# A change to a kernel

A Trainium2 kernel in raw Bass. Each change is traced through the code before it is run; then its result is given, and at the end why.

## The inputs

From the reference program:

~~~python
kernel_name = 'mk_prb_d1_jaxref_r8_cccf64'
_drawn_inputs = setup_inputs
def setup_inputs(seed: int=0):
    np.random.seed(seed)
    _w = jnp.asarray
    def _L0_attn_setup():
        import jax, jax.numpy as jnp
        import numpy as np
        HIDDEN = 256
        NUM_HEADS = 16
        Q_A_RANK = 192
        KV_A_RANK = 64
        Q_NOPE = 128
        Q_ROPE = 64
        Q_HEAD = Q_NOPE + Q_ROPE
        V_HEAD = 128
        K_PE = Q_ROPE
        ROPE_THETA = 10000.0
        ROPE_SCALE = 1.0
        EPS = 1e-06
        def rms_norm(x, w):
            var = jnp.mean(jnp.square(x), axis=-1, keepdims=True)
            return x * jax.lax.rsqrt(var + EPS) * w
        def rotate_half(x):
            x1, x2 = jnp.split(x, 2, axis=-1)
            return jnp.concatenate([-x2, x1], axis=-1)
        def apply_rotary(x, cos, sin):
            return x * cos + rotate_half(x) * sin
        key = jax.random.key(seed)
        ks = jax.random.split(key, 9)
        def init(k, shape):
            fan_in = shape[0]
            return (jax.random.normal(k, shape, dtype=jnp.float32) / np.sqrt(fan_in)).astype(jnp.float32)
        B, S = (2, 256)
        return {'h': jax.random.normal(ks[0], (B, S, HIDDEN), dtype=jnp.float32), 'w_q_a': init(ks[1], (HIDDEN, Q_A_RANK)), 'g_q_a': jnp.ones((Q_A_RANK,), dtype=jnp.float32), 'w_q_b': init(ks[2], (Q_A_RANK, NUM_HEADS * Q_HEAD)), 'w_kv_a': init(ks[3], (HIDDEN, KV_A_RANK + K_PE)), 'g_kv_a': jnp.ones((KV_A_RANK,), dtype=jnp.float32), 'w_kv_b': init(ks[4], (KV_A_RANK, NUM_HEADS * (Q_NOPE + V_HEAD))), 'w_o': init(ks[5], (NUM_HEADS * V_HEAD, HIDDEN))}
    _L0_attn_in = _L0_attn_setup()
    def _L0_ffn_setup():
        import jax, jax.numpy as jnp
        import numpy as np
        B, S, H = (2, 128, 256)
        E, K, F = (64, 8, 96)
        CAP = 64
        key = jax.random.key(seed)
        k1, k2, k3, k4, k5 = jax.random.split(key, 5)
        scale_h = 1.0 / np.sqrt(H)
        scale_f = 1.0 / np.sqrt(F)
        return {'hidden_states': jax.random.normal(k1, (B, S, H), jnp.float32), 'router_w': jax.random.normal(k2, (E, H), jnp.float32) * scale_h, 'w_gate': jax.random.normal(k3, (E, H, F), jnp.float32) * scale_h, 'w_up': jax.random.normal(k4, (E, H, F), jnp.float32) * scale_h, 'w_down': jax.random.normal(k5, (E, F, H), jnp.float32) * scale_f}
    _L0_ffn_in = _L0_ffn_setup()
    _d = {'L0_attn_h': _L0_attn_in['h'], 'L0_attn_w_q_a': _L0_attn_in['w_q_a'], 'L0_attn_g_q_a': _L0_attn_in['g_q_a'], 'L0_attn_w_q_b': _L0_attn_in['w_q_b'], 'L0_attn_w_kv_a': _L0_attn_in['w_kv_a'], 'L0_attn_g_kv_a': _L0_attn_in['g_kv_a'], 'L0_attn_w_kv_b': _L0_attn_in['w_kv_b'], 'L0_attn_w_o': _L0_attn_in['w_o'], 'L0_ffn_router_w': _L0_ffn_in['router_w'], 'L0_ffn_w_gate': _L0_ffn_in['w_gate'], 'L0_ffn_w_up': _L0_ffn_in['w_up'], 'L0_ffn_w_down': _L0_ffn_in['w_down']}
    _x0 = _d['L0_attn_h']
    _d['L0_attn_h'] = jax.random.normal(jax.random.fold_in(jax.random.key(seed), 1), (4, 512, 256), dtype=_x0.dtype)
    del _x0
    return _d
def setup_inputs(seed=0):
    import zlib
    import numpy as np
    out = dict(_drawn_inputs(seed))
    spreads = {'L0_attn_g_q_a': (1.0, 0.2), 'L0_attn_g_kv_a': (1.0, 0.2)}
    factors = {}
    for name, (base, spread) in spreads.items():
        noise = np.random.default_rng([zlib.crc32(name.encode()), seed]).standard_normal(out[name].shape)
        drawn = base * np.exp(spread * noise) if base else spread * noise
        out[name] = jnp.asarray(drawn.astype(out[name].dtype))
    for name, factor in factors.items():
        out[name] = (out[name] * factor).astype(out[name].dtype)
    return out
~~~

## The kernel

This version passes the check below. Parts that the changes do not touch are left out, as marked.

~~~python
from contextlib import ExitStack
import concourse.bass as bass
from concourse import mybir
ALU = mybir.AluOpType
ACT = mybir.ActivationFunctionType
AX = mybir.AxisListType
F32 = mybir.dt.float32
F16 = mybir.dt.float16
BF16 = mybir.dt.bfloat16
U32 = mybir.dt.uint32
P = 128
B, S, H = 4, 512, 256
T = B * S
NH, NOPE, ROPE, VD = 16, 128, 64, 128
RQ, RK = 192, 64
E, TOPK, F, CAP = 64, 8, 96, 64
NB = T // P
QB = S // P
HP = NH // 2
NC = H // P
# ... lines 21 to 35 stand in the diff
    pos = np.arange(S, dtype=np.float32)
    inv = (1.0 / np.float32(10000.0) ** (np.arange(0, ROPE, 2, dtype=np.float32) / np.float32(ROPE))).astype(np.float32)
    ang = (pos[:, None] * inv[None, :]).astype(np.float32)
    cos, sin = np.cos(ang).astype(np.float32), np.sin(ang).astype(np.float32)
    for i in range(QB):
        rows = slice(i * P, (i + 1) * P)
        c[:, C_COS + i * 64:C_COS + (i + 1) * 64] = np.concatenate([cos[rows], cos[rows]], 1)
# ... lines 43 to 60 stand in the diff
            return ctx.enter_context(nc.sbuf_tensor(name, shape, dt))
        def sem(name):
            return ctx.enter_context(nc.semaphore(name))
        qreg = sb("queries", [P, B * HP * 2 * 2 * S], F16)
        Q = qreg[:, :].rearrange("p (b h s l q) -> p b h s l q", b=B, h=HP, s=2, l=2)
        KT = sb("keys_t", [P, 2, T], F16)
        V = sb("values", [P, NB, RK], F32)
        WVO = sb("w_values_out", [P, 2, HP, H], F16)
        cst = sb("constants", [P, C_MASK], F32)
# ... lines 70 to 77 stand in the diff
        def room(n):
            a = early[:, at[0]:at[0] + n]
            at[0] += n
            return a
        xnT = room(NC * T).rearrange("p (c t) -> p c t", c=NC)
        x_sb = room(NB * H).rearrange("p (j n) -> p j n", n=H)
        WQ0 = room(NH * RQ).rearrange("p (h n) -> p h n", h=NH)
        WQ1 = room(NH * RQ).rearrange("p (h n) -> p h n", h=NH)
        WKV = room(NH * 256).rearrange("p (h n) -> p h n", h=NH)
        WO = room(NH * H).rearrange("p (h n) -> p h n", h=NH)
# ... lines 88 to 94 stand in the diff
        ssq, rv, rsd, rr, rt = (room(2 * NB).rearrange("p (a j) -> p a j", a=2) for _ in range(5))
        gq = room(2)
# ... lines 97 to 115 stand in the diff
            at[0] += n
            return a
        WC0 = lot(2 * NH * P // 2).bitcast(F16).rearrange("p (l n) -> p l n", l=2)
        WC1 = lot(NH * P // 2).bitcast(F16)
# ... lines 120 to 139 stand in the diff
        WD = []
        for _ in range(4):
            WGU.append(lot(2 * 2 * NC * F).rearrange("p (e g n) -> p e g n", e=2, g=2))
            WD.append(lot(2 * H).rearrange("p (e n) -> p e n", e=2))
        at[0] = 0
        MA, MB, XR, OUT = ([lot(H) for _ in range(4)] for _ in range(4))
        nmax = small[:, 0:8].rearrange("p (g s) -> p g s", s=2)
        sums = small[:, 8:16].rearrange("p (g s) -> p g s", s=2)
        rinv = small[:, 16:24].rearrange("p (g s) -> p g s", s=2)
# ... lines 149 to 155 stand in the diff
        s_kss, s_rv, s_rsd, s_rr, s_qan = (sem(n) for n in ("s_kss", "s_rv", "s_rsd", "s_rr", "s_qan"))
        s_cb, s_wt, s_wte, s_cmb, s_vo = (sem(n) for n in ("s_cb", "s_wt", "s_wte", "s_cmb", "s_vo"))
        s_hic, s_loc, s_hivo, s_lovo, s_pehi, s_pelo = (
            sem(n) for n in ("s_hic", "s_loc", "s_hivo", "s_lovo", "s_pehi", "s_pelo"))
        s_warm = sem("s_warm")
# ... lines 161 to 168 stand in the diff
        s_nrm = [sem(f"s_nrm{s}") for s in range(2)]
        s_pt = [sem(f"s_pt{s}") for s in range(2)]
        s_pte = [sem(f"s_pte{s}") for s in range(2)]
# ... lines 172 to 179 stand in the diff
        def unit(u):
            return u // QB, IORDER[u % QB]
        def heads(a, n=NH):
            return a.rearrange("p (h n) -> p h n", h=n)
        def after(eng, semaphore, value):
            if not isinstance(value, int) or value > 0:
                eng.wait_ge(semaphore, value)
        def one(i):
            return bass.ds(i, 1)
        @block.sync
        def _(sp):
            sp.dma_start(cst[:, :], consts[:, 0:C_MASK]).then_inc(s_cst, 16)
            sp.dma_start(late_c, consts[:, C_MASK:C_W]).then_inc(s_cst, 16)
            for g in range(QB):
                sp.dma_start(x_sb[:, 4 * g:4 * g + 4, :], x_d[:, 4 * g:4 * g + 4, :]).then_inc(s_x[g], 16)
            sp.dma_start(WQ0.rearrange("p h n -> p (h n)"), w_q_b[0:P, :]).then_inc(s_whead, 16)
# ... lines 196 to 214 stand in the diff
                                 w[bass.ds(p * 2, 2), :, :].rearrange("e (p c) f -> p e (c f)", c=NC))\
# ... lines 216 to 234 stand in the diff
            refill(0, False)
            with sp.Fori(1, HP - 1) as hp:
                refill(hp, False)
            refill(HP - 1, True)
            sp.wait_ge(s_add, 16 * PAIRS)
            sp.wait_ge(s_pv, UNITS * HP)
            moe_v = [moe_d[a * MROWS:a * MROWS + T, :].rearrange("(j p) n -> p j n", p=P) for a in range(2)]
            def load_base(n, j):
                sp.dma_start(XR[n], x_d[:, one(j), :].rearrange("p a n -> p (a n)")).then_inc(s_bl[n], 16)
                for dst, a in ((MA, 0), (MB, 1)):
                    sp.dma_start(dst[n], moe_v[a][:, one(j), :].rearrange("p a n -> p (a n)")).then_inc(s_bl[n], 16)
            def store(n, j):
                sp.wait_ge(s_o, j + 1)
                sp.dma_start(out_d[:, one(j), :].rearrange("p a n -> p (a n)"), OUT[n]).then_inc(s_out[n], 16)
# ... lines 249 to 254 left out
            for n in range(4):
                store(n, (B - 1) * 4 + n)
            for n in range(4):
                sp.wait_ge(s_out[n], 16 * B)
# ... lines 259 to 270 stand in the diff
            pool.wait_ge(s_a, NB)
            pool.tensor_tensor(ROPA.rearrange("p (b i) n -> p b i n", i=QB), kpe, cosk, ALU.mult).then_inc(s_ropk, 1)
            for n in range(2):
                o = 32 * n
                pool.tensor_tensor(ROPB.rearrange("p (b i) n -> p b i n", i=QB)[:, :, :, o:o + 32],
                                   kpe[:, :, :, 32 - o:64 - o], sink[:, :, :, o:o + 32], ALU.mult).then_inc(s_ropk, 1)
# ... lines 277 to 296 stand in the diff
                pool.wait_ge(s_rin, g + 1)
                meet(u % 4)
                for s in range(2):
                    t = PR[u % 4][:, s, 0:nk]
# ... lines 301 to 318 stand in the diff
            with pool.Fori(1, HP - 1) as hp:
                step(hp, False)
            step(HP - 1, True)
            def base(n, b):
                pool.wait_ge(s_bl[n], b * 48 + 48)
                pool.tensor_tensor(XR[n], XR[n], MA[n], ALU.add).then_inc(s_base, 1)
                pool.wait_ge(s_base, (b * 4 + n) * 2 + 1)
                pool.tensor_tensor(XR[n], XR[n], MB[n], ALU.add).then_inc(s_base, 1)
# ... lines 327 to 330 left out
        def _(act):
            act.dma_start(rt_row[0:E, :], router_w).then_inc(s_wa, 16)
# ... lines 333 to 338 left out
            act.dma_start(gq[:, 0:1], g_q_a[0:P].unsqueeze(1)).then_inc(s_g, 16)
            act.dma_start(gq[0:RQ - P, 1:2], g_q_a[P:RQ].unsqueeze(1)).then_inc(s_g, 16)
            act.dma_start(gkv, g_kv_a.unsqueeze(0).broadcast_to([P, RK])).then_inc(s_g, 16)
# ... lines 342 to 348 left out
            def xt_out(g):
                for c in range(NC):
                    act.wait_ge(s_xt, g * NC + c + 1)
                    act.activation(xnT[:, c, g * S:(g + 1) * S], bank[:, c, :], ACT.Copy).then_inc(s_xte, 1)
            def first_out(j):
                act.wait_ge(s_a, j + 1)
                act.activation(AL[:, j, :], bank[:, 2 + j % 2, 0:A_W], ACT.Copy).then_inc(s_al, 1)
# ... lines 356 to 363 left out
                for n in range(4):
                    first_out(4 * g + n)
            act.wait_ge(s_rv, 2)
# ... lines 367 to 373 stand in the diff
            act.activation(heads(WC1)[0:64, :, 64:P], WQ1[0:64, :, NOPE:RQ], ACT.Copy,
                           scale=gs[0:64, 1:2]).then_inc(s_pehi, 1)
            for hd in range(NH + 1):
                if hd < NH:
# ... lines 378 to 380 left out
                    act.activation(WT[hd % 2], bank[:, 4 + hd % 2, 0:320], ACT.Copy).then_inc(s_wte, 1)
                if hd >= 2 and hd % 2 == 0:
                    act.wait_ge(s_vo, hd)
                    n = hd // 2 - 1
                    act.activation(WVO[:, 0, n, :], bank[:, (2 + n) % 4, 0:H], ACT.Copy).then_inc(s_hivo, 1)
# ... lines 386 to 393 left out
            act.activation(KR[:, :, 0:RK], V[:, :, :], ACT.Copy).then_inc(s_kr, 1)
            for g in range(QB):
                act.wait_ge(s_kt, g + 1)
                act.activation(KT[:, 0, g * S:(g + 1) * S], bank[:, g % 2, :], ACT.Copy).then_inc(s_khi, 1)
            for g in range(QB):
                for c in range(2):
                    n = 2 * g + c
                    act.wait_ge(s_qa, n + 1)
                    act.activation(QA[:, 2 * c, g * S:(g + 1) * S], bank[:, 2 + n % 2, :], ACT.Copy).then_inc(s_qahi, 1)
            def nope(g, m):
                act.wait_ge(s_ropa, g + 1)
                act.activation(QR[m % 2][:, :, 0:64], bank[:, m % 4, :].rearrange("p (h n) -> p h n", h=4)[:, :, 0:64],
                               ACT.Copy).then_inc(s_nope, 1)
            def q_high(g, b, m):
                act.wait_ge(s_qt, g + 1)
                n, cols = m % 4, slice((m // 4) * P, (m // 4 + 1) * P)
                act.activation(Q[:, one(b), 2 * n:2 * n + 2, :, 0, cols].rearrange("p a h s q -> p (a h s) q"),
                               bank[:, 4 + n, :].rearrange("p (h q) -> p h q", h=4), ACT.Copy).then_inc(s_qhi, 1)
# ... lines 412 to 416 left out
                    q_high(g, b, m)
            act.wait_ge(s_moe0, 16)
# ... lines 419 to 424 stand in the diff
            def exps(g, u):
                _, i = unit(u % UNITS)
                nk = (i + 1) * P
                act.wait_ge(s_max, g + 1)
# ... lines 429 to 432 left out
            def pt_out(g, u):
                _, i = unit(u % UNITS)
                nk = (i + 1) * P
                act.wait_ge(s_pt[1], g + 1)
                act.activation(PT[u % 2][:, 1, 0:nk], bank[:, 5, 0:nk], ACT.Copy).then_inc(s_pte[1], 1)
            def o_high(g, hp, u):
                b, i = unit(u)
                act.wait_ge(s_pv, g + 1)
                act.activation(Q[:, b, one(hp), 0, 0, i * P:(i + 1) * P].rearrange("p a q -> p (a q)"),
                               bank[:, 6, 0:P], ACT.Copy).then_inc(s_ohi, 1)
            def experts(g, hp, u):
                q, f = u // 4, u % 4
                p = hp * 4 + q
                if f == 0:
                    act.wait_ge(s_f, g + 1)
                    act.activation(XBT.rearrange("p c n -> p (c n)"), bank[:, 7, 0:H], ACT.Copy).then_inc(s_xbt, 1)
                if f == 1:
                    act.wait_ge(s_f, g + 1)
                    act.activation(EG, bank[:, 7, 0:F], ACT.Exp, scale=-1.0).then_inc(s_eg, 1)
                if f == 2:
                    act.wait_ge(s_f, g + 1)
                    act.activation(HMT[0:F, :], bank[0:F, 7, 0:P], ACT.Copy).then_inc(s_hmt, 1)
            act.wait_ge(s_qt, 4 * NB)
# ... lines 456 to 474 left out
        def _(dve):
            step = [0]
            def link(ins):
                step[0] += 1
                ins.then_inc(s_dv, 1)
                dve.wait_ge(s_dv, step[0])
# ... lines 481 to 488 stand in the diff
                    ins = dve.bn_stats(bn6[:, j, :], x_sb[:, j, :])
                link(ins)
# ... lines 491 to 501 left out
            for g in range(QB):
                dve.wait_ge(s_sd, g + 1)
                a = slice(4 * g, 4 * g + 4)
                link(rsqrt(rs[:, a], sd[:, a], ve[:, a], nt[:, a]))
                for j in range(4 * g, 4 * g + 4):
# ... lines 507 to 513 stand in the diff
            for j in range(NB):
                dve.wait_ge(s_al, j + 1)
# ... lines 516 to 520 left out
            dve.wait_ge(s_ssq, NB)
            dve.tensor_scalar(rv[:, 0, :], ssq[:, 0, :], 1.0 / RQ, RMS_EPS, ALU.mult, ALU.add).then_inc(s_rv, 1)
            dve.tensor_scalar(rv[:, 1, :], ssq[:, 1, :], 1.0 / RK, RMS_EPS, ALU.mult, ALU.add).then_inc(s_rv, 1)
            for j in range(NB):
# ... lines 525 to 536 stand in the diff
            dve.wait_ge(s_rr, 1)
            for j in range(NB):
# ... lines 539 to 559 stand in the diff
            link(dve.scalar_tensor_tensor(out=den[:, 2, :], in0=den[:, 0, :], scalar=1e-20, in1=den[:, 1, :],
                                          op0=ALU.mult, op1=ALU.add))
            dve.reciprocal(den[:, 0, :], den[:, 2, :]).then_inc(s_den, 1)
# ... lines 563 to 566 left out
            low_scaled(heads(WC0[:, 1, :])[:, :, 64:P], WQ0[:, :, NOPE:RQ], gs[:, 0:1],
                       heads(WC0[:, 0, :])[:, :, 64:P]).then_inc(s_pelo, 1)
            low_scaled(heads(WC1)[64:P, :, 64:P], WQ1[0:64, :, NOPE:RQ], gs[0:64, 1:2],
                       heads(WC1)[0:64, :, 64:P]).then_inc(s_pelo, 1)
            for n in range(HP):
# ... lines 572 to 574 left out
                if n % 4 == 3:
# ... lines 576 to 578 left out
                    low_scaled(heads(WC0[:, 1, :])[:, a, 0:64], heads(bank[:, 6, :], 8), gs[:, 0:1],
                               heads(WC0[:, 0, :])[:, a, 0:64]).then_inc(s_loc, 1)
                    low_scaled(heads(WC1)[64:P, a, 0:64], heads(bank[0:64, 7, :], 8), gs[0:64, 1:2],
                               heads(WC1)[0:64, a, 0:64]).then_inc(s_loc, 1)
            for g in range(QB):
                dve.wait_ge(s_khi, g + 1)
                cols = slice(g * S, (g + 1) * S)
                dve.tensor_tensor(KT[:, 1, cols], bank[:, g % 2, :], KT[:, 0, cols], ALU.subtract).then_inc(s_klo, 1)
            for g in range(QB):
                for c in range(2):
# ... lines 589 to 591 left out
                    dve.tensor_tensor(QA[:, 2 * c + 1, cols], bank[:, 2 + n % 2, :], QA[:, 2 * c, cols],
                                      ALU.subtract).then_inc(s_qalo, 1)
            def rotate(g, m):
                i = (m // 4) % QB
                pe = heads(bank[:, m % 4, :], 4)[:, :, 64:P]
                qr, tmp = QR[m % 2], RT[m % 2]
# ... lines 598 to 600 left out
                dve.wait_ge(s_proj, g + 1)
                after(dve, s_qt, g - 1)
# ... lines 603 to 615 stand in the diff
                    if not last or m + 1 < 16:
# ... lines 617 to 627 stand in the diff
                dve.wait_ge(s_sc, g + 1)
                x = 2 * (u % 2)
# ... lines 630 to 634 left out
            def pt_out(g, u):
                _, i = unit(u % UNITS)
# ... lines 637 to 639 left out
            def o_low(g, hp, u):
                b, i = unit(u)
# ... lines 642 to 655 stand in the diff
                    dve.wait_ge(s_hd, p * 3 + 1)
                    dve.reciprocal(RG, D1).then_inc(s_hd, 1)
                    dve.wait_ge(s_hd, p * 3 + 2)
                    dve.tensor_tensor(GR, bank[:, 7, 0:F], RG, ALU.mult).then_inc(s_hd, 1)
                    dve.wait_ge(s_hd, p * 3 + 3)
# ... lines 661 to 666 stand in the diff
                if u < 2:
                    recip(u, u)
            pt_out(0, 0)
            def attend(hp, last):
                for u in range(UNITS):
# ... lines 672 to 678 stand in the diff
                        recip(g + 2, u + 2)
                    if not last or u + 1 < UNITS:
# ... lines 681 to 686 left out
            def finish(b, n):
# ... lines 688 to 691 left out
                dve.tensor_tensor(OUT[n], bank[:, n, 0:H], XR[n], ALU.add).then_inc(s_o, 1)
# ... lines 693 to 698 left out
        def _(pe):
# ... lines 700 to 704 left out
            def x_t(g):
                pe.wait_ge(s_xn, g + 1)
# ... lines 707 to 722 left out
            for g in range(QB):
                if g + 1 < QB:
# ... lines 725 to 739 stand in the diff
                if hd >= 2:
                    pe.wait_ge(s_wte, hd - 1)
# ... lines 742 to 745 left out
                pe.transpose(o[:, 256:320], WKV[0:64, hd, NOPE:256], ident[0:64, 0:64]).then_inc(s_wt, 1)
            def head_products(hd):
# ... lines 748 to 753 left out
                if k == 7:
                    ins.then_inc(s_cmb, 1)
# ... lines 756 to 762 stand in the diff
                pe.matmul(bank[r:r + 64, (2 + n) % 4, 0:H], w[:, 256:320], WO[:, hd, :], start=True, stop=True)\
                    .then_inc(s_vo, 1)
# ... lines 765 to 770 left out
            pe.wait_ge(s_lovo, HP)
# ... lines 772 to 777 left out
            pe.wait_ge(s_qan, NB)
# ... lines 779 to 796 left out
            def q_t(g, m):
                pe.wait_ge(s_rope, g + 1)
# ... lines 799 to 802 left out
                ins.then_inc(s_qt, 1)
# ... lines 804 to 809 left out
            pe.wait_ge(s_klo, QB)
            pe.wait_ge(s_qalo, 2 * QB)
# ... lines 812 to 832 left out
            def probs_t(g, u):
                _, i = unit(u)
# ... lines 835 to 849 left out
                ins.then_inc(s_pv, 1)
            def experts(g, hp, u):
# ... lines 852 to 858 stand in the diff
                if f == 1:
                    pe.wait_ge(s_xbt, p + 1)
                    pe.wait_ge(s_w[q], hp * 48 + 48)
                    for c in range(NC):
                        for e in range(2):
                            r = 64 * e
                            ins = pe.matmul(bank[r:r + 64, 7, 0:2 * F].rearrange("p (g n) -> p g n", g=2),
                                            XBT[:, c, r:r + 64], WGU[q][:, e, :, c * F:(c + 1) * F],
                                            start=(c == 0), stop=(c == NC - 1))
                if f == 2:
                    pe.wait_ge(s_hm, p + 1)
                    ins = pe.transpose(bank[0:F, 7, 0:P], HM, ident)
                if f == 3:
                    pe.wait_ge(s_hmt, p + 1)
                    for e in range(2):
                        r = 64 * e
# ... lines 875 to 880 stand in the diff
                scores(u, 0, u)
            probs_t(0, 0)
            def attend(hp, last):
# ... lines 884 to 903 left out
            pe.wait_ge(s_exp, UNITS * HP)
            pe.wait_ge(s_olo, UNITS * HP)
# ... lines 906 to 933 left out
~~~

## The check

Each version is built for the chip and then run in the instruction-level simulator with its race detector on. The run must end, and the outputs must be finite and agree with the reference within bounds. A version can fail by a data race, a semaphore race, a deadlock, NaN or inf, wrong values, a read of memory that it has not written, or a refusal by the build. The simulator fills memory that was never written with NaN and refuses most reads of bytes that still belong to an earlier tile. The race detector takes semaphore waits and drains, with what follows from them, as order. Queue order serves between TensorE's matmuls and transposes, except in the row-tile case below; on another engine it does not order a compute instruction's write after an earlier compute instruction's read, whatever the distance. It also counts as data races, when nothing orders them, two engines on one PSUM bank and 32-partition quadrant, reads included; two matmuls from different row tiles of one tiling mode into one bank and quadrant; and two Pool instructions in which different Q7 cores both read or both write the same 16 partitions, the cores being counted from each operand's start partition. A wait on an engine's compute instruction covers its earlier compute instructions. Most reads of SBUF or PSUM bytes last written under another tensor's name are refused, padding included.

## Change 1, to the kernel above

~~~diff
--- before.py
+++ after.py
@@ -21,15 +21,12 @@
 SCALE = float((NOPE + ROPE) ** -0.5)
 LN_EPS, RMS_EPS = 1e-5, 1e-6
 A_DUP, A_KV, A_PE, A_RT, A_W = RQ, RQ + 64, RQ + 64 + RK, RQ + 64 + RK + ROPE, RQ + 64 + RK + ROPE + E
-R_WT, R_ID, R_W = H, H + E, H + E + 1
-SLOTS = E * CAP
+R_WT, R_W = H, H + E
 MROWS = T + CAP
-C_COS, C_SIN, C_ID, C_KEY, C_TOK, C_OFF, C_DEF, C_MASK, C_TRI, C_W = (
-    0, 256, 512, 640, 704, 720, 721, 722, 850, 978)
+C_COS, C_SIN, C_ID, C_KEY, C_OFF, C_SLOT, C_MASK, C_W = 0, 256, 512, 640, 656, 658, 659, 787
 IORDER = [3, 2, 1, 0]
 UNITS = B * QB
 PAIRS = E // 2
-NSC = NB * TOPK
 def table():
     import numpy as np
     c = np.zeros((P, C_W), np.float32)
@@ -43,18 +40,17 @@
         c[:, C_SIN + i * 64:C_SIN + (i + 1) * 64] = np.concatenate([-sin[rows], sin[rows]], 1)
     p = np.arange(P)
     c[:, C_ID:C_ID + P] = np.eye(P)
-    c[:, C_KEY:C_KEY + E] = SLOTS - CAP * np.arange(E)[None, :]
-    c[:, C_TOK:C_TOK + NB] = p[:, None] + P * np.arange(NB)[None, :]
-    c[:, C_OFF] = np.where(p < CAP, 0, MROWS)
-    c[:, C_DEF] = T + p % CAP
+    c[:, C_KEY:C_KEY + NB] = T - (p[:, None] + P * np.arange(NB)[None, :])
+    c[:, C_OFF + 1] = np.where(p < CAP, 0, MROWS)
+    c[:, C_SLOT] = p % CAP
     c[:, C_MASK:C_MASK + P] = np.where(p[None, :] > p[:, None], -1e30, 0.0)
-    c[:, C_TRI:C_TRI + P] = p[:, None] < p[None, :]
     return c
 def mla_moe_kernel(nc, h, w_q_a, g_q_a, w_q_b, w_kv_a, g_kv_a, w_kv_b, w_o, router_w, w_gate, w_up,
                    w_down, consts, out):
     x_d = h.rearrange("b (i p) n -> p (b i) n", p=P)
     out_d = out.rearrange("b (i p) n -> p (b i) n", p=P)
-    slots_d = nc.dram_tensor("expert_slots", [SLOTS, R_W], F32, kind="Internal").ap()
+    rows_d = nc.dram_tensor("token_rows", [T + CAP, R_W], F32, kind="Internal").ap()
+    first_d = nc.dram_tensor("first_tokens", [E, CAP], F32, kind="Internal").ap()
     moe_d = nc.dram_tensor("moe_sums", [2 * MROWS, H], F32, kind="Internal").ap()
     with ExitStack() as ctx:
         def sb(name, shape, dt):
@@ -70,8 +66,11 @@
         ident = cst[:, C_ID:C_ID + P]
         identb = sb("identity_bf16", [P, P], BF16)
         maskb = sb("causal_mask", [P, P], BF16)
-        trib = sb("earlier_token", [P, P], BF16)
-        onesb = sb("ones_bf16", [P, P], BF16)
+        KM = sb("first_of_halves", [P, 2 * CAP], F32)
+        K64 = sb("first_of_all", [E, CAP], F32)
+        KX = sb("first_by_slot", [P, PAIRS], F32)
+        ROWNO = sb("slot_rows", [P, PAIRS], F32)
+        EMPTY = sb("slot_empty", [P, PAIRS], F32)
         small = sb("small", [P, 64], F32)
         early = qreg[:, :].bitcast(F32)
         at = [0]
@@ -88,7 +87,7 @@
         AL = room(NB * A_W).rearrange("p (j n) -> p j n", n=A_W)
         WA = room(NC * A_W).rearrange("p (c n) -> p c n", c=NC)
         rt_row = room(H)
-        late_c = room(2 * P)
+        late_c = room(P)
         bn6 = room(NB * 6).rearrange("p (j n) -> p j n", n=6)
         mv = room(NB * 2).rearrange("p (j n) -> p j n", n=2)
         ve, sd, rs, nt = (room(NB) for _ in range(4))
@@ -97,19 +96,22 @@
         gs = room(2)
         gkv = room(RK)
         M8 = room(NB * 8).rearrange("p (j n) -> p j n", n=8)
-        K8 = room(NB * 8).rearrange("p (j n) -> p j n", n=8)
         den = room(3 * NB).rearrange("p (a j) -> p a j", a=3)
         sq_junk = room(RQ)
         kv_junk = room(RK)
         zrow = room(R_W)
         assert at[0] <= B * HP * 2 * S
         WT = [KT[:, n, :].bitcast(F32)[:, 0:320] for n in range(2)]
-        LR, SEL, EX, KEY = (x_sb.rearrange("p j n -> p (j n)")[:, i * NB * E:(i + 1) * NB * E]
+        LR, SEL, EX, KEYT = (x_sb.rearrange("p j n -> p (j n)")[:, i * NB * E:(i + 1) * NB * E]
                             .rearrange("p (j e) -> p j e", e=E) for i in range(4))
+        SELK, KEYT = LR.rearrange("p (j a) e -> p j a e", a=2), KEYT.rearrange("p j e -> p (j e)")
         ROPA, ROPB = (xnT[:, 0, i * NB * E:(i + 1) * NB * E].rearrange("p (j e) -> p j e", e=E) for i in range(2))
         KR = xnT[:, 1, :].rearrange("p (j n) -> p j n", n=P)
-        dest = sb("destinations", [P, NB, 8], U32)
-        work = sb("work", [P, 13840], F32)
+        work = sb("work", [P, 13824], F32)
+        xb0 = sb("expert_rows0", [P, R_W], F32)
+        wcol = sb("slot_weights", [P, 2], F32)
+        WCOL = [wcol[:, n:n + 1] for n in range(2)]
+        idx = sb("indices", [P, 8], U32)
         at[0] = 0
         def lot(n):
             a = work[:, at[0]:at[0] + n]
@@ -120,20 +122,16 @@
         QA = lot(4 * T // 2).bitcast(F16).rearrange("p (k t) -> p k t", k=4)
         QR = [lot(512).rearrange("p (h n) -> p h n", h=4) for _ in range(2)]
         RT = [lot(256).rearrange("p (h n) -> p h n", h=4) for _ in range(2)]
-        SELB, PREB = (QR[n].rearrange("p h n -> p (h n)").bitcast(BF16).rearrange("p (j e) -> p j e", e=E)
-                      for n in range(2))
         rows_at = at[0]
         ROWS = lot(NB * R_W).rearrange("p (j n) -> p j n", n=R_W)
         at[0] = 0
         PR = [lot(2 * S).rearrange("p (s k) -> p s k", s=2) for _ in range(4)]
         PT = [lot(2 * S).rearrange("p (s k) -> p s k", s=2) for _ in range(2)]
-        XB = [lot(R_W) for _ in range(2)]
+        XB = [xb0[:, :], lot(R_W)]
         Y = [lot(H) for _ in range(2)]
         XBT = lot(H).rearrange("p (c n) -> p c n", c=NC)
         EG, D1, RG, GR, HM = (lot(F) for _ in range(5))
         HMT = lot(P)
-        WCOL = [lot(1) for _ in range(2)]
-        IDX = [lot(1).bitcast(U32) for _ in range(2)]
         assert at[0] <= rows_at
         at[0] = rows_at
         WGU = []
@@ -149,7 +147,7 @@
         bank = ctx.enter_context(nc.psum_tensor("psum", [P, 8, 512], F32))
         s_cst, s_wa, s_g, s_whead, s_wo = (sem(n) for n in ("s_cst", "s_wa", "s_g", "s_whead", "s_wo"))
         s_x = [sem(f"s_x{g}") for g in range(QB)]
-        s_ones, s_zrow, s_init, s_moe0 = sem("s_ones"), sem("s_zrow"), sem("s_init"), sem("s_moe0")
+        s_zrow, s_rowsd, s_moe0 = sem("s_zrow"), sem("s_rowsd"), sem("s_moe0")
         s_dv, s_dvr = sem("s_dve_step"), sem("s_dve_route")
         s_var, s_sd, s_xn, s_xt, s_xte = (sem(n) for n in ("s_var", "s_sd", "s_xn", "s_xt", "s_xte"))
         s_rt, s_rte, s_a, s_al, s_ssq = (sem(n) for n in ("s_rt", "s_rte", "s_a", "s_al", "s_ssq"))
@@ -161,8 +159,9 @@
         s_ropk, s_den, s_rowsw = sem("s_ropk"), sem("s_den"), sem("s_rowsw")
         s_v, s_kr, s_kt, s_khi, s_klo = (sem(n) for n in ("s_v", "s_kr", "s_kt", "s_khi", "s_klo"))
         s_qa, s_qahi, s_qalo = sem("s_qa"), sem("s_qahi"), sem("s_qalo")
-        s_sub, s_ex, s_sel, s_pos, s_dest, s_rows, s_scat = (
-            sem(n) for n in ("s_sub", "s_ex", "s_sel", "s_pos", "s_dest", "s_rows", "s_scat"))
+        s_sub, s_ex, s_sel, s_selk, s_selt, s_key = (
+            sem(n) for n in ("s_sub", "s_ex", "s_sel", "s_selk", "s_selt", "s_key"))
+        s_tk, s_first, s_firstd, s_kx, s_no = (sem(n) for n in ("s_tk", "s_first", "s_firstd", "s_kx", "s_no"))
         s_proj, s_ropa, s_rope, s_nope, s_qt, s_qhi, s_qlo = (
             sem(n) for n in ("s_proj", "s_ropa", "s_rope", "s_nope", "s_qt", "s_qhi", "s_qlo"))
         s_sc, s_max, s_exp, s_rin = (sem(n) for n in ("s_sc", "s_max", "s_exp", "s_rin"))
@@ -172,8 +171,9 @@
         s_pv, s_ohi, s_olo = sem("s_pv"), sem("s_ohi"), sem("s_olo")
         s_w = [sem(f"s_w{q}") for q in range(4)]
         s_xb = [sem(f"s_xb{q}") for q in range(2)]
-        s_f, s_xbt, s_eg, s_hd, s_hm, s_hmt, s_y, s_idx, s_add = (
-            sem(n) for n in ("s_f", "s_xbt", "s_eg", "s_hd", "s_hm", "s_hmt", "s_y", "s_idx", "s_add"))
+        s_wc = [sem(f"s_wc{q}") for q in range(2)]
+        s_f, s_xbt, s_eg, s_hd, s_hm, s_hmt, s_y, s_add = (
+            sem(n) for n in ("s_f", "s_xbt", "s_eg", "s_hd", "s_hm", "s_hmt", "s_y", "s_add"))
         s_base, s_bl, s_fin, s_o = sem("s_base"), [sem(f"s_bl{n}") for n in range(4)], sem("s_fin"), sem("s_o")
         s_out = [sem(f"s_out{n}") for n in range(4)]
         block = ctx.enter_context(nc.Block())
@@ -196,19 +196,21 @@
             sp.dma_start(WQ1.rearrange("p h n -> p (h n)")[0:RQ - P, :], w_q_b[P:RQ, :]).then_inc(s_whead, 16)
             sp.dma_start(WKV.rearrange("p h n -> p (h n)")[0:RK, :], w_kv_b).then_inc(s_whead, 16)
             sp.dma_start(WO, w_o.rearrange("(h v) n -> v h n", v=VD)).then_inc(s_wo, 16)
-            sp.wait_ge(s_zrow, 2)
-            sp.dma_start(slots_d.rearrange("(a p) n -> p a n", p=P),
-                         zrow.unsqueeze(1).broadcast_to([P, SLOTS // P, R_W])).then_inc(s_init, 16)
+            sp.wait_ge(s_zrow, 1)
+            sp.dma_start(rows_d[T:T + CAP, :], zrow[0:CAP, :]).then_inc(s_rowsd, 16)
             sp.dma_start(moe_d.rearrange("(a p) n -> p a n", p=P),
                          zrow[:, 0:H].unsqueeze(1).broadcast_to([P, 2 * MROWS // P, H])).then_inc(s_moe0, 16)
-            def load_slots(q, p):
-                k = q % 2
-                sp.dma_start(XB[k], slots_d[bass.ds(p * P, P), :]).then_inc(s_xb[k], 16)
+            rows_v = rows_d[0:T, :].rearrange("(j p) n -> p j n", p=P)
+            sp.wait_ge(s_xn, QB)
+            sp.dma_start(rows_v[:, :, 0:H], ROWS[:, :, 0:H]).then_inc(s_rowsd, 16)
+            sp.wait_ge(s_rowsw, 1)
+            sp.dma_start(rows_v[:, :, R_WT:R_W], ROWS[:, :, R_WT:R_W]).then_inc(s_rowsd, 16)
+            def slot_weights(k, n, p):
+                sp.wait_ge(s_xb[k], n * 16)
                 for e in range(2):
-                    sp.dma_start(WCOL[k][e * CAP:(e + 1) * CAP, :],
-                                 slots_d[bass.ds(p * P + e * CAP, CAP), bass.ds(p * 2 + (R_WT + e), 1)],
-                                 allow_slow_non_contiguous=True)\
-                        .then_inc(s_xb[k], 16)
+                    r = slice(e * CAP, (e + 1) * CAP)
+                    sp.dma_start(WCOL[k][r, :], XB[k][r, bass.ds(p * 2 + (R_WT + e), 1)],
+                                 allow_slow_non_contiguous=True).then_inc(s_wc[k], 16)
             def load_weights(q, p):
                 for g, w in enumerate((w_gate, w_up)):
                     sp.dma_start(WGU[q][:, :, g, :],
@@ -216,19 +218,23 @@
                         .then_inc(s_w[q], 16)
                 sp.dma_start(WD[q][0:F, :, :], w_down[bass.ds(p * 2, 2), :, :].rearrange("e f n -> f e n"))\
                     .then_inc(s_w[q], 16)
-            sp.wait_ge(s_scat, 16 * NSC)
-            sp.wait_ge(s_qt, 4 * NB)
-            load_slots(0, 0)
-            load_weights(0, 0)
-            load_slots(1, 1)
-            for q in range(1, 4):
+            sp.wait_ge(s_rowsd, 48)
+            for q in range(4):
                 load_weights(q, q)
+            sp.wait_ge(s_first, 8)
+            sp.dma_start(first_d, K64[:, :]).then_inc(s_firstd, 16)
+            sp.wait_ge(s_firstd, 16)
+            for e in range(2):
+                sp.dma_start(KX[e * CAP:(e + 1) * CAP, :], first_d.rearrange("(a e) c -> e c a", e=2)[e],
+                             allow_slow_non_contiguous=True).then_inc(s_kx, 16)
+            slot_weights(0, 1, 0)
+            slot_weights(1, 1, 1)
             def refill(hp, last):
                 for q in range(4):
                     p = hp * 4 + q
                     if not last or q < 2:
                         sp.wait_ge(s_y, p + 1)
-                        load_slots(q, p + 2)
+                        slot_weights(q % 2, hp * 2 + q // 2 + 2, p + 2)
                     if not last:
                         sp.wait_ge(s_f, p * 4 + 4)
                         load_weights(q, p + 4)
@@ -259,12 +265,16 @@
         @block.gpsimd
         def _(pool):
             pool.memset(small[:, 40:41], 1.0).then_inc(s_warm, 1)
-            pool.memset(onesb[:, :], 1.0).then_inc(s_ones, 1)
-            pool.memset(zrow[:, 0:R_ID], 0.0).then_inc(s_zrow, 1)
+            pool.memset(zrow, 0.0).then_inc(s_zrow, 1)
             pool.wait_ge(s_rr, 1)
             for j in range(NB):
                 pool.tensor_scalar(AL[:, j, 0:A_KV], AL[:, j, 0:A_KV], rr[:, 0, j:j + 1], 1.0, ALU.mult,
                                    ALU.mult).then_inc(s_qan, 1)
+            pool.wait_ge(s_sel, 1)
+            for n in range(2):
+                a = slice(8 * n, 8 * n + 8)
+                pool.tensor_tensor(SELK[:, :, n, :], SEL[:, a, :], cst[:, C_KEY + 8 * n:C_KEY + 8 * n + 8].unsqueeze(2)
+                                   .broadcast_to([P, 8, E]), ALU.mult).then_inc(s_selk, 1)
             kpe = AL[:, :, A_PE:A_RT].rearrange("p (b i) n -> p b i n", i=QB)
             cosk, sink = (cst[:, c:c + 256].rearrange("p (i n) -> p i n", i=QB).unsqueeze(1)
                           .broadcast_to([P, B, QB, ROPE]) for c in (C_COS, C_SIN))
@@ -277,20 +287,17 @@
             pool.wait_ge(s_ropk, 3)
             pool.tensor_tensor(KR[:, :, RK:P], ROPA, ROPB, ALU.add).then_inc(s_kr, 1)
             pool.wait_ge(s_den, 1)
-            pool.tensor_tensor(ROWS[:, :, R_WT:R_ID], EX, den[:, 0, :].unsqueeze(2).broadcast_to([P, NB, E]),
+            pool.tensor_tensor(ROWS[:, :, R_WT:R_W], EX, den[:, 0, :].unsqueeze(2).broadcast_to([P, NB, E]),
                                ALU.mult).then_inc(s_rowsw, 1)
-            pool.wait_ge(s_init, 16)
-            pool.wait_ge(s_dest, 1)
-            pool.wait_ge(s_rows, 1)
-            pool.wait_ge(s_rowsw, 1)
-            for j in range(NB):
-                for k in range(TOPK):
-                    pool.indirect_dma_start(slots_d, bass.IndirectOffsetOnAxis(dest[:, j, k:k + 1], 0),
-                                            ROWS[:, j, :], None, bounds_check=SLOTS - 1,
-                                            oob_is_err=False).then_inc(s_scat, 16)
-            pool.wait_ge(s_moe0, 16)
             def meet(cell):
                 pool.tensor_tensor(small[0:1, 32 + cell:33 + cell], cst[0:1, 0:1], cst[0:1, 0:1], ALU.add)
+            def fetch(q, p):
+                pool.wait_ge(s_no, p + 1)
+                after(pool, s_y, p - 1)
+                meet(8 + q)
+                pool.indirect_dma_start(XB[q % 2], None, rows_d,
+                                        bass.IndirectOffsetOnAxis(idx[:, 2 * q:2 * q + 1], 0),
+                                        bounds_check=T + CAP - 1).then_inc(s_xb[q % 2], 16)
             def norm(g, u):
                 _, i = unit(u % UNITS)
                 nk = (i + 1) * P
@@ -301,18 +308,32 @@
                     pool.tensor_scalar(t, t, rinv[:, u % 4, s:s + 1], 1.0, ALU.mult, ALU.mult).then_inc(s_nrm[s], 1)
             def add_rows(q, p):
                 pool.wait_ge(s_y, p + 1)
-                pool.wait_ge(s_idx, p + 1)
                 after(pool, s_add, p * 16)
                 meet(4 + q)
-                pool.indirect_dma_start(moe_d, bass.IndirectOffsetOnAxis(IDX[q % 2], 0), Y[q % 2], None,
+                pool.indirect_dma_start(moe_d, bass.IndirectOffsetOnAxis(idx[:, 2 * q + 1:2 * q + 2], 0), Y[q % 2], None,
                                         bounds_check=2 * MROWS - 1, compute_op=ALU.add).then_inc(s_add, 16)
+            def rope(g, m):
+                pool.wait_ge(s_ropa, g + 1)
+                qr = QR[m % 2][:, :, 64:P]
+                pool.tensor_tensor(qr, qr, RT[m % 2], ALU.add).then_inc(s_rope, 1)
+            with pool.Fori(0, B) as b:
+                for m in range(16):
+                    rope(b * 16 + m, m)
+            pool.wait_ge(s_rowsd, 48)
+            fetch(0, 0)
+            pool.wait_ge(s_qt, 4 * NB)
+            fetch(1, 1)
+            pool.wait_ge(s_moe0, 16)
             for u in range(2):
                 norm(u, u)
             def step(hp, last):
                 for u in range(UNITS):
                     g = hp * UNITS + u
+                    q = u // 4
                     if not last or u + 2 < UNITS:
                         norm(g + 2, u + 2)
+                    if u % 4 == 0 and not (last and q == 3) and not (isinstance(hp, int) and hp == 0 and q == 0):
+                        fetch((q + 1) % 4, hp * 4 + q + 1)
                     if u % 4 == 3:
                         add_rows(u // 4, hp * 4 + u // 4)
             step(0, False)
@@ -367,7 +388,9 @@
             act.activation(rsd, rv, ACT.Sqrt).then_inc(s_rsd, 1)
             act.wait_ge(s_sub, 1)
             act.activation(EX, EX, ACT.Exp).then_inc(s_ex, 1)
-            act.wait_ge(s_cb, 5)
+            act.wait_ge(s_selt, 1)
+            act.activation(KEYT, bank[:, 0:2, :].rearrange("p a n -> p (a n)"), ACT.Copy).then_inc(s_key, 1)
+            act.wait_ge(s_cb, 4)
             act.wait_ge(s_whead, 48)
             act.activation(heads(WC0[:, 0, :])[:, :, 64:P], WQ0[:, :, NOPE:RQ], ACT.Copy,
                            scale=gs[:, 0:1]).then_inc(s_pehi, 1)
@@ -419,6 +442,7 @@
             act.wait_ge(s_rowsw, 1)
             nope(0, 0)
             queries(0, False)
+            act.wait_ge(s_tk, 15)
             with act.Fori(1, B - 1) as b:
                 queries(b, False)
             queries(B - 1, True)
@@ -481,8 +505,6 @@
             dve.wait_ge(s_cst, 32)
             dve.tensor_copy(identb[:, :], ident).then_inc(s_cb, 1)
             dve.tensor_copy(maskb[:, :], late_c[:, 0:P]).then_inc(s_cb, 1)
-            dve.tensor_copy(trib[:, :], late_c[:, P:2 * P]).then_inc(s_cb, 1)
-            dve.tensor_copy(zrow[:, R_ID:R_W], cst[:, C_DEF:C_DEF + 1]).then_inc(s_zrow, 1)
             for g in range(QB):
                 dve.wait_ge(s_x[g], 16)
                 for j in range(4 * g, 4 * g + 4):
@@ -507,7 +529,6 @@
                     ins = dve.tensor_scalar(ROWS[:, j, 0:H], x_sb[:, j, :], mv[:, j, 0:1], rs[:, j:j + 1],
                                             ALU.subtract, ALU.mult)
                 ins.then_inc(s_xn, 1)
-            dve.tensor_copy(ROWS[:, :, R_ID:R_W], cst[:, C_TOK:C_TOK + NB].unsqueeze(2)).then_inc(s_rows, 1)
             dve.wait_ge(s_g, 48)
             dve.tensor_scalar(gs[:, 0:1], gq[:, 0:1], SCALE, None, ALU.mult).then_inc(s_cb, 1)
             dve.tensor_scalar(gs[0:64, 1:2], gq[0:64, 1:2], SCALE, None, ALU.mult).then_inc(s_cb, 1)
@@ -525,12 +546,7 @@
                 ins = dve.match_replace(LR[:, j, :], M8[:, j, :], AL[:, j, A_RT:A_W], -3e38)
             link(ins)
             logits = AL[:, :, A_RT:A_W]
-            link(dve.tensor_tensor(SEL, LR, logits, ALU.not_equal))
-            dve.tensor_copy(SELB, SEL)
-            link(dve.memset(PREB[:, 0, :], 0.0))
-            for j in range(1, NB - 1):
-                link(dve.tensor_tensor(PREB[:, j, :], PREB[:, j - 1, :], SELB[:, j - 1, :], ALU.add))
-            dve.tensor_tensor(PREB[:, NB - 1, :], PREB[:, NB - 2, :], SELB[:, NB - 2, :], ALU.add).then_inc(s_sel, 1)
+            dve.tensor_tensor(SEL, LR, logits, ALU.not_equal).then_inc(s_sel, 1)
             dve.tensor_tensor(EX, logits, M8[:, :, 0:1].broadcast_to([P, NB, E]), ALU.subtract).then_inc(s_sub, 1)
             dve.wait_ge(s_rsd, 1)
             rsqrt(rr, rsd, rv, rt).then_inc(s_rr, 1)
@@ -539,21 +555,8 @@
                 ins = dve.scalar_tensor_tensor(out=V[:, j, :], in0=AL[:, j, A_KV:A_PE], scalar=rr[:, 1, j:j + 1],
                                                in1=gkv, op0=ALU.mult, op1=ALU.mult)
             ins.then_inc(s_v, 1)
-            dve.wait_ge(s_pos, 1)
-            for n in range(2):
-                a = slice(8 * n, 8 * n + 8)
-                pos = heads(bank[:, n, :], 8)
-                dve.scalar_tensor_tensor(out=LR[:, a, :], in0=pos, scalar=float(CAP), in1=SEL[:, a, :],
-                                         op0=ALU.is_lt, op1=ALU.mult)
-                ins = dve.tensor_tensor(KEY[:, a, :], cst[:, C_KEY:C_KEY + E].unsqueeze(1).broadcast_to([P, 8, E]), pos,
-                                        ALU.subtract)
-            link(ins)
-            link(dve.tensor_tensor(KEY, KEY, LR, ALU.mult))
-            for j in range(NB):
-                ins = dve.max(K8[:, j, :], KEY[:, j, :])
-            link(ins)
-            dve.tensor_scalar(dest[:, :, :], K8, -1.0, float(SLOTS), ALU.mult, ALU.add).then_inc(s_dest, 1)
             dve.wait_ge(s_ex, 1)
+            dve.wait_ge(s_sel, 1)
             link(dve.tensor_reduce(den[:, 0, :], EX, AX.X, ALU.add))
             link(dve.tensor_tensor(EX, EX, SEL, ALU.mult))
             link(dve.tensor_reduce(den[:, 1, :], EX, AX.X, ALU.add))
@@ -603,13 +606,35 @@
                 dve.tensor_tensor(qr[:, :, 64:P], pe, cos, ALU.mult)
                 dve.tensor_tensor(tmp.rearrange(halves, a=2), pe.rearrange(halves, a=2)[:, :, ::-1, :],
                                   sin.rearrange(halves, a=2), ALU.mult).then_inc(s_ropa, 1)
-                dve.wait_ge(s_ropa, g + 1)
-                dve.tensor_tensor(qr[:, :, 64:P], qr[:, :, 64:P], tmp, ALU.add).then_inc(s_rope, 1)
             def q_low(g, b, m):
                 dve.wait_ge(s_qhi, g + 1)
                 n, cols = m % 4, slice((m // 4) * P, (m // 4 + 1) * P)
                 q = [Q[:, one(b), 2 * n:2 * n + 2, :, l, cols].rearrange("p a h s q -> p (a h s) q") for l in range(2)]
                 dve.tensor_tensor(q[1], heads(bank[:, 4 + n, :], 4), q[0], ALU.subtract).then_inc(s_qlo, 1)
+            def first_of_halves(n):
+                after(dve, s_tk, 2 * n)
+                dve.max(KM[:, 8 * n:8 * n + 8], KEYT).then_inc(s_tk, 1)
+                if n < 7:
+                    dve.wait_ge(s_tk, 2 * n + 1)
+                    dve.match_replace(KEYT, KM[:, 8 * n:8 * n + 8], KEYT, 0.0).then_inc(s_tk, 1)
+            def first_of_all(n):
+                if n == 0:
+                    dve.wait_ge(s_tk, 15)
+                    dve.tensor_copy(KM[0:E, CAP:2 * CAP], KM[E:P, 0:CAP]).then_inc(s_tk, 1)
+                dve.wait_ge(s_tk, 16 + n)
+                dve.max(K64[:, 8 * n:8 * n + 8], KM[0:E, :]).then_inc(s_first, 1)
+                if n < 7:
+                    dve.wait_ge(s_first, n + 1)
+                    dve.match_replace(KM[0:E, :], K64[:, 8 * n:8 * n + 8], KM[0:E, :], 0.0).then_inc(s_tk, 1)
+            def row_numbers():
+                dve.wait_ge(s_kx, 32)
+                dve.tensor_scalar(EMPTY[:, :], KX[:, :], 0.0, cst[:, C_SLOT:C_SLOT + 1], ALU.is_equal, ALU.mult)
+                link(dve.tensor_scalar(ROWNO[:, :], KX[:, :], -1.0, float(T), ALU.mult, ALU.add))
+                link(dve.tensor_tensor(ROWNO[:, :], ROWNO[:, :], EMPTY[:, :], ALU.add))
+            def indices(q, p):
+                after(dve, s_add, (p - 3) * 16)
+                dve.tensor_tensor(idx[:, 2 * q:2 * q + 2], ROWNO[:, one(p)].broadcast_to([P, 2]),
+                                  cst[:, C_OFF:C_OFF + 2], ALU.add).then_inc(s_no, 1)
             def queries(b, last):
                 for m in range(16):
                     g = b * 16 + m
@@ -617,11 +642,20 @@
                         rotate(g + 1, m + 1)
                     if m > 0:
                         q_low(g - 1, b, m - 1)
+                    if isinstance(b, int) and not last:
+                        if m < 8:
+                            first_of_halves(m)
+                        else:
+                            first_of_all(m - 8)
                 q_low(b * 16 + 15, b, 15)
             rotate(0, 0)
+            dve.wait_ge(s_key, 1)
             queries(0, False)
             with dve.Fori(1, B - 1) as b:
                 queries(b, False)
+            row_numbers()
+            for q in range(2):
+                indices(q, q)
             queries(B - 1, True)
             def row_max(g, u):
                 _, i = unit(u % UNITS)
@@ -642,14 +676,13 @@
                 dve.wait_ge(s_ohi, g + 1)
                 o = [Q[:, b, one(hp), 0, l, i * P:(i + 1) * P].rearrange("p a q -> p (a q)") for l in range(2)]
                 dve.tensor_tensor(o[1], bank[:, 6, 0:P], o[0], ALU.subtract).then_inc(s_olo, 1)
-            def experts(g, hp, u):
+            def experts(g, hp, u, last):
                 q, f = u // 4, u % 4
                 p = hp * 4 + q
                 if f == 0:
                     after(dve, s_add, p * 16 - 16)
-                    dve.wait_ge(s_xb[q % 2], (hp * 2 + q // 2) * 48 + 48)
-                    dve.tensor_tensor(IDX[q % 2], XB[q % 2][:, R_ID:R_W], cst[:, C_OFF:C_OFF + 1], ALU.add)\
-                        .then_inc(s_idx, 1)
+                    if not (last and q == 3) and not (isinstance(hp, int) and hp == 0 and q == 0):
+                        indices((q + 1) % 4, p + 1)
                 if f == 1:
                     dve.wait_ge(s_eg, p + 1)
                     dve.tensor_scalar(D1, EG, 1.0, None, ALU.add).then_inc(s_hd, 1)
@@ -661,6 +694,7 @@
                     dve.tensor_tensor(HM, bank[:, 7, F:2 * F], GR, ALU.mult).then_inc(s_hm, 1)
                 if f == 3:
                     dve.wait_ge(s_f, g + 1)
+                    dve.wait_ge(s_wc[q % 2], (hp * 2 + q // 2) * 32 + 32)
                     dve.tensor_scalar(Y[q % 2], bank[:, 7, 0:H], WCOL[q % 2], None, ALU.mult).then_inc(s_y, 1)
             for u in range(3):
                 row_max(u, u)
@@ -672,7 +706,7 @@
                     g = hp * UNITS + u
                     if u > 0:
                         o_low(g - 1, hp, u - 1)
-                    experts(g, hp, u)
+                    experts(g, hp, u, last)
                     if not last or u + 3 < UNITS:
                         row_max(g + 3, u + 3)
                     if not last or u + 2 < UNITS:
@@ -725,15 +759,11 @@
                     x_t(g + 1)
                 for n in range(4):
                     first(4 * g + n)
-            pe.wait_ge(s_cb, 3)
-            pe.wait_ge(s_ones, 1)
-            pe.wait_ge(s_sel, 1)
-            for n in range(2):
-                a = slice(8 * n, 8 * n + 8)
-                pe.matmul(bank[:, n, :], trib[:, :], SELB[:, a, :].rearrange("p j e -> p (j e)"), start=True, stop=False)
-                ins = pe.matmul(bank[:, n, :], onesb[:, :], PREB[:, a, :].rearrange("p j e -> p (j e)"), start=False,
-                                stop=True)
-            ins.then_inc(s_pos, 1)
+            pe.wait_ge(s_selk, 2)
+            for j in range(NB // 2):
+                ins = pe.transpose(bank[:, j // 4, (j % 4) * P:(j % 4 + 1) * P],
+                                   SELK[:, j, :, :].rearrange("p a e -> p (a e)"), ident)
+            ins.then_inc(s_selt, 1)
             pe.wait_ge(s_whead, 48)
             pe.wait_ge(s_wo, 16)
             def head_t(hd):
@@ -756,7 +786,7 @@
                 if hd == 0:
                     pe.wait_ge(s_al, NB)
                 if hd == 4:
-                    pe.wait_ge(s_dest, 1)
+                    pe.wait_ge(s_key, 1)
                 if n >= 4 and hd % 2 == 0:
                     pe.wait_ge(s_lovo, n - 3)
                 r = 64 * (hd % 2)
@@ -852,7 +882,7 @@
                 q, f = u // 4, u % 4
                 p = hp * 4 + q
                 if f == 0:
-                    pe.wait_ge(s_xb[q % 2], (hp * 2 + q // 2) * 48 + 48)
+                    pe.wait_ge(s_xb[q % 2], (hp * 2 + q // 2) * 16 + 16)
                     after(pe, s_y, p)
                     for c in range(NC):
                         ins = pe.transpose(bank[:, 7, c * P:(c + 1) * P], XB[q % 2][:, c:H:NC], ident)
@@ -875,6 +905,7 @@
                         ins = pe.matmul(bank[r:r + 64, 7, 0:H], HMT[0:F, r:r + 64], WD[q][0:F, e, :], start=True,
                                         stop=True)
                 ins.then_inc(s_f, 1)
+            pe.wait_ge(s_cb, 2)
             pe.wait_ge(s_nope, 4 * NB)
             pe.wait_ge(s_qlo, 4 * NB)
             for u in range(3):
~~~

### Trace

1. Hunks in order.
   - Constants: R_W = 320, C_KEY 640, C_OFF 656, C_SLOT 658, C_MASK 659, C_W 787.
   - `table()`: keys T - token, offsets, slot numbers.
   - DRAM: `slots_d` gives way to `rows_d` and `first_d`.
   - SBUF: trib, onesb, dest out; KM, K64, KX, ROWNO, EMPTY, xb0, wcol, idx in; work shrinks to 13824.
   - `early`: late_c halved, K8 out; SELK is a view of LR, KEYT is the fourth quarter of x_sb.
   - Semaphores: s_rowsd, s_selk, s_selt, s_key, s_tk, s_first, s_firstd, s_kx, s_no, s_wc.
   - SP: rows written out, slot weights copied. Pool: SELK, `rope`, `fetch`. ACT: KEYT copy, `act.wait_ge(s_tk, 15)`. DVE: top-64 search in `queries`. PE: eight transposes in banks 0 and 1.

2. Space. In bytes per partition: queries 131072, keys_t 8192, values 4096, w_values_out 8192, constants 2636, identb, maskb and small 768, KM 512, K64 256, KX/ROWNO/EMPTY 384, work 55296, xb0 1280, wcol 8, idx 32. The sum is 212724. The Trainium skill's page on SBUF leaves about 208 KiB after the descriptor scratch. It fits by about 100 bytes, and rounding constants, wcol and idx up to 32 bytes adds only 44.

3. Work layout. WC0 2048, WC1 1024, QA 4096, QR 1024, RT 512 give rows_at = 8704; ROWS adds 5120, total 13824. Four WGU plus WD are 4 * 1280 = 5120, the same range. The second layout ends at 7840, below 8704, so the assert holds.

4. Are weights loaded over ROWS too early? `sp.wait_ge(s_rowsd, 48)` needs all three increments of 16, so both reads of ROWS are complete. PE's reads of ROWS precede s_a, s_al, s_den and s_rowsw, on which SP waited. Ordered.

5. SELK over LR. DVE's last read of LR is the `not_equal` that increments s_sel, and Pool waits `s_sel, 1` before writing. Pool's cst reads follow s_rr, behind DVE's `s_cst, 32`. PE waits `s_selk, 2`. Block j, shape [128, 128], lands in bank j//4: partition a*64+e, columns j*128+p. That gives 1024 keys per half and expert, matching KEYT [128, 1024].

6. Banks 0 and 1. ACT copies them after `s_selt, 1` and increments s_key. PE first reuses bank 0 at hd = 4 (n = 2, (2+2)%4 = 0) behind `pe.wait_ge(s_key, 1)`. The s_cb count becomes identb, maskb and two gs = 4, as ACT now waits. PE's late `s_cb, 2` covers identb and maskb.

7. Where does KEYT lie, and who else writes there? In `early`, counted in fp32, xnT takes NC*T = 4096 (0..4095) and x_sb 4096..8191. KEYT is slice i = 3 of x_sb: 7168..8191. The same tensor holds Q as fp16, `p (b h s l q)`: one h is 2*2*512 fp16 = 1024 fp32, one b is 8192 fp32. KEYT is therefore exactly Q with b = 0, h = 7.

8. Who writes Q b = 0, h = 7? `q_high(g, b, m)` writes `Q[:, one(b), 2 * n:2 * n + 2, :, 0, cols]` with n = m % 4. At b = 0, m = 3 that is h 6 and 7, cols 0..127, both s. In fp32 offsets this hits 7168..7231 and 7680..7743, inside KEYT. m = 7, 11 and 15 hit it again.

9. When does DVE need KEYT? `queries(0, False)` runs `first_of_halves(m)` for m = 0..7, each reading KEYT through `dve.max(KM[...], KEYT)` and, for n < 7, rewriting it by `match_replace`. The last read is at m = 7.

10. Does a wait keep ACT away? `act.wait_ge(s_tk, 15)` stands after ACT's `queries(0, False)`, so it guards b = 1 onward only. Before queries(0), ACT waits on s_moe0 and s_rowsw, neither reached through the search. Another route is `act.wait_ge(s_qt, g + 1)`. q_high(3) needs s_qt = 4, PE's q_t(3) needs s_rope 4, Pool's rope(3) needs s_ropa 4, and DVE's rotate(3) is issued at m = 2 before first_of_halves(2). That chain covers DVE work up to first_of_halves(1).

11. Could an interleaved nope(4) tighten this? The body of ACT's `queries` is left out. If nope(4) precedes q_high(3), it waits s_ropa 5, from rotate(4), issued at DVE m = 3. The DVE order there is rotate(4), q_low(2), first_of_halves(3). The wait then covers first_of_halves(2) but not (3). A later rotate(5) cannot be required, because DVE issues it at m = 4, while Pool's rope(3) and PE's q_t(3) do not need it.

12. Is first_of_halves(3) instead behind the ACT write? Its preceding q_low(2) waits `s_qhi, 3`, which is q_high(2); q_high(3) would be s_qhi 4. Hence `dve.max(KM[:, 24:32], KEYT)` and its `match_replace` are unordered with ACT's write of the same bytes in either direction.

13. The trips after that: at DVE m = 4, q_low(3) waits `s_qhi, 4` and writes the l = 1 half in the same h = 7. first_of_halves(4) then reads query bits in place of keys on every schedule. Even a lucky order at m = 3 leaves the token lists corrupted.

14. zrow, at 31828..32147, lies in b = 3, h = 7. DVE's `row_numbers` waits s_kx 32, behind SP's s_rowsd 48, before rotate(49), which the ACT write at g = 51 depends on. Covered.

15. Remaining places, briefly. `first_of_all(0)` waits s_tk 15, then moves KM partitions 64..127 to 0..63 and takes s_tk to 16; later counts run 17 to 23. SP waits s_first 8 before storing K64. KX's two loads of 16 meet `s_kx, 32`. fetch(1,1) writes work bytes shared with QA, behind `s_qt, 4 * NB`. xb0 and idx are tensors of their own.

16. Weighing. KEYT shares bytes with Q of batch 0, and the only wait protecting it comes after batch 0's queries. The unordered pair at m = 3 (ACT q_high(3) against DVE first_of_halves(3)) is met first and exists on every schedule. Wrong expert rows, possibly non-finite garbage, would follow from m = 4. The expected failure is a data race in SBUF.

Verdict before the run: it fails with a data race (chance of passing: 4 in 100).

### Result

The version failed with a data race.

~~~text
RaceCondition: Single-core race (core 0)
WRITE(queries) without proper synchronization with prior op READ(queries) which is DVE instruction #216, but this WRITE is only synchronized with DVE instructions through #214.
Prior Instruction I-2391 : DVE Max wait:S[s_tk]>=6 out=[dt.float32@first_of_halves_set+24:[[128, 128], [1, 8]]] in=[dt.float32@queries_set+7168:[[32768, 128], [1, 1024]]]  update:S[s_tk]++1
Current Instruction I-1200 : ACT Activation wait:S[s_qt]>=4 out=[dt.float16@queries_set+12288:[[65536, 128], [1024, 4], [1, 128]]] in=[dt.float32@psum_set+3584:[[4096, 128], [1, 512]], 0, 1, 0] func=ActivationFunctionType.Copy  update:S[s_qhi]++1
~~~

## Trying a fix

Steps 7, 8, 10 and 12 already found this fault. DVE `Max` #216, waiting `s_tk` 6, is `first_of_halves(3)` reading KEYT at queries+7168. ACT's write, waiting `s_qt` 4, is `q_high(3)` at fp16 offset 12288; its ordering reaches only #214. KEYT needs bytes outside batch 0.

~~~diff
--- before.py
+++ after.py
@@ -86,4 +86,5 @@
         WO = room(NH * H).rearrange("p (h n) -> p h n", h=NH)
         AL = room(NB * A_W).rearrange("p (j n) -> p j n", n=A_W)
+        key_at = at[0]
         WA = room(NC * A_W).rearrange("p (c n) -> p c n", c=NC)
         rt_row = room(H)
@@ -103,7 +104,7 @@
         assert at[0] <= B * HP * 2 * S
         WT = [KT[:, n, :].bitcast(F32)[:, 0:320] for n in range(2)]
-        LR, SEL, EX, KEYT = (x_sb.rearrange("p j n -> p (j n)")[:, i * NB * E:(i + 1) * NB * E]
-                            .rearrange("p (j e) -> p j e", e=E) for i in range(4))
-        SELK, KEYT = LR.rearrange("p (j a) e -> p j a e", a=2), KEYT.rearrange("p j e -> p (j e)")
+        LR, SEL, EX = (x_sb.rearrange("p j n -> p (j n)")[:, i * NB * E:(i + 1) * NB * E]
+                       .rearrange("p (j e) -> p j e", e=E) for i in range(3))
+        SELK, KEYT = LR.rearrange("p (j a) e -> p j a e", a=2), early[:, key_at:key_at + NB * E]
         ROPA, ROPB = (xnT[:, 0, i * NB * E:(i + 1) * NB * E].rearrange("p (j e) -> p j e", e=E) for i in range(2))
         KR = xnT[:, 1, :].rearrange("p (j n) -> p j n", n=P)
~~~

KEYT moves to 29696..30719, the 896 words of WA and 128 of `rt_row`: exactly batch 3, h 5. PE's projections precede `s_selt`, so both should be dead when ACT writes KEYT, and `act.wait_ge(s_tk, 15)` precedes every batch 3 write. No space or count changes. The risks are a left-out later use of WA or `rt_row`, and a second fault in the untested search or fetch path. Chance of passing: 80 in 100.

The patched version passed the check.

The pass confirms that `KEYT` over `WA` and the start of `rt_row` removes the race, and that no second fault in the search or fetch path shows in the check; the patched version was not run on a chip. The patch cures the fault and keeps the whole change. `act.wait_ge(s_tk, 15)` still stands before batches 1 and 2, which do not share bytes with `KEYT`; it could stand before `queries(B - 1, True)`.

## Why change 1 failed

The deciding rule is in the check's text and the message: only semaphore waits and drains, with what follows from them, order two engines. The Trainium skill's overview likewise says that engines synchronize only through semaphores.

Before the change, DVE finished all its work on `KEY`, in the same quarter of `x_sb`, ahead of `rotate(0, 0)`. ACT's wait on `s_qt` therefore covered it.

A chip would be harmed. From the code, `q_low(3)` waits for ACT's write and precedes `first_of_halves(4)` on DVE, so later searches read query bits.

The trace in hindsight. The forecast of a data race was right. Steps 7, 8, 10 and 12 decided it and hold. Step 11 left open whether `nope(4)` precedes `q_high(3)`, its lines being left out; coverage through #214 but not #216 fits its account that `rotate(4)` is covered. The sums of steps 2 and 3 recount to 212724, 8704 and 7840. Step 14 closes only the `s_rowsd` reader of `zrow`; SP's `moe_d` fill reads it too, and `act.wait_ge(s_moe0, 16)` covers that. Step 4 on readers of `ROWS` rests partly on left-out lines. The patched version's pass agrees with both steps and with step 15. The wrong rows of steps 13 and 16 never showed in a run, since the race stopped the failing version first.

To carry over. When scratch is carved out of a buffer that is filled later batch by batch, compute which batch and head own its bytes, and check that semaphore waits, with what follows from them, order every use of the scratch before the first later write that reaches those bytes.
